# A change to a kernel

A Trainium2 kernel in raw Bass. Each change is traced through the code before it is run; then its result is given, and at the end why.

## The inputs

From the reference program:

~~~python
kernel_name = 'mk_conv_attn_hybrid_d2_conv_nchw256_r4_91917a'
~~~

The reference program's inputs, by name, type and shape:

~~~text
x: float32 [32, 64, 32, 32]
L0_conv_info_w: float32 [16, 64]
L0_conv_info_b: float32 [16]
L0_conv_mask_w: float32 [16, 64]
L0_conv_mask_b: float32 [16]
L0_conv_out_w: float32 [64, 256]
L0_conv_out_b: float32 [64]
L1_attn_Wq: float32 [64, 64]
L1_attn_Wk: float32 [64, 64]
L1_attn_Wv: float32 [64, 64]
L1_attn_Wm: float32 [64, 64]
L1_attn_W1: float32 [128, 128]
L1_attn_W2: float32 [128, 64]
L1_attn_g1: float32 [64]
L1_attn_b1: float32 [64]
L1_attn_g2: float32 [64]
L1_attn_b2: float32 [64]
L1_ffn_gate_w: float32 [64, 8]
L1_ffn_gate_b: float32 [8]
L1_ffn_W1: float32 [8, 64, 128]
L1_ffn_b1: float32 [8, 128]
L1_ffn_W2: float32 [8, 128, 64]
L1_ffn_b2: float32 [8, 64]
~~~

## The kernel

This version passes the check below. Parts that the changes do not touch are left out, as marked.

~~~python
from contextlib import ExitStack
import numpy as np
import concourse.bass as bass
from concourse import mybir
F32 = mybir.dt.float32
F32R = mybir.dt.float32r
I32 = mybir.dt.int32
ALU = mybir.AluOpType
ACT = mybir.ActivationFunctionType
AX_X = mybir.AxisListType.X
P = 128
C = 64
IMGS = 32
T = 1024
PAIRS = IMGS // 2
G = 2
GROUPS = PAIRS // G
CH = 512
NCH = T // CH
TB = T // P
IC = 16
E = 8
HD = 8
HID = 128
EP = E // 2
CH_UNITS = E * NCH
US = G * CH_UNITS
VW = P + 2
LN_EPS = 1e-5
ATT_EPS = 1e-6
LNS = 4
COLS = {}
_at = 0
for _name, _width in [
    ("wim", 64), ("ow", 2 * C), ("center", P), ("wq", P), ("wk", P), ("wv", P),
    ("wm_t", P), ("w1", HID), ("w2_t", HID), ("headmask", P), ("pairavg", P), ("ident", P),
    ("fold", C), ("w2e", E * C), ("gw", 2 * E), ("gb", 2 * TB * E), ("rank", 2 * TB * E), ("cols", 32),
]:
    COLS[_name] = (_at, _width)
    _at += _width
NW = _at
B_IM, B_OUT, G1, B1, G2, B2, B1E, B2E = 0, 1, 2, 3, 4, 5, 8, 16
NREP = 6
NSEL = 2 * EP
NORMS = 2 * TB
FAR = 1e30
HEADS = P // HD
RSQRT_GUESS = float(0x5F3759DF - 0x400000 - 0x80000000)
SCHEDULE = [
# ... lines 50 to 60 left out
CHAIN_STEPS = (1 + LNS) * 11
ROUTER_STEPS = 14
ROUTER = ("gates", "gate_exp", "choose_1", "choose_2", "gate_rows", "first_unit")
assert sum(n for _, n in SCHEDULE) == US
TAIL = sum(n for _, n in SCHEDULE[:[name for name, _ in SCHEDULE].index("first_unit")])
def build(nc, x, wpack, w1e, reps, out):
    xd = x.rearrange("(n two) c t -> n (two c) t", two=2)
    od = out.rearrange("(n two) c t -> n (two c) t", two=2)
    with ExitStack() as ctx:
        def sb(name, shape, dt=F32):
            return ctx.enter_context(nc.sbuf_tensor(name, shape, dt))
        def sem(name):
            return ctx.enter_context(nc.semaphore(name))
        def sems(name):
            return [sem(f"{name}{g}") for g in range(G)]
        W = sb("W", [P, NW])
        X = sb("X", [P, G, T])
        XB = sb("XB", [P, 2, G, T])
        XN = sb("XN", [P, G, T])
        T1 = sb("T1", [P, G, T])
        T2 = sb("T2", [P, G, T])
        BIG = sb("BIG", [P, G, 4, T])
        IM = sb("IM", [P, G, T], F32R)
        XF = sb("XF", [P, 2, G, T])
        CWB = sb("CWB", [P, G, E, T])
        RT = sb("RT", [P, G, 5 * P + NORMS])
        CWR = sb("CWR", [P, G, P])
        gates_hbm = nc.dram_tensor("gates_hbm", (G, 2 * E, T), F32).ap()
        KVM = sb("KVM", [P, G, P])
        KS = sb("KS", [P, G, HEADS])
        RZ = sb("RZ", [P, G, TB, HEADS])
        SM = sb("SM", [P, 4, G, NORMS])
        H = sb("H", [P, 2, 2, CH])
        TM = sb("TM", [P, 2, CH])
        WMC = sb("WMC", [P, P])
        W2C = sb("W2C", [P, C])
        W1G = sb("W1G", [P, HID])
        BH = sb("BH", [P, 1])
        BT = sb("BT", [P, 1])
        W1E = sb("W1E", [P, E, HID])
        B2S = sb("B2S", [P, 2, EP])
        REP = sb("REP", [P, NREP, P], F32R)
        ST = sb("ST", [P, G, 32])
        def psum(name, columns):
            return ctx.enter_context(nc.psum_tensor(name, [P, columns], F32))
        R = [psum(f"R{s}", T) for s in range(G)]
        HP = psum("HP", 2 * CH)
        YC = [psum(f"YC{k}", CH) for k in range(2)]
        def w(name, rows=slice(0, P)):
            a, n = COLS[name]
            return W[rows, a:a + n]
        def col(k, rows=slice(0, P)):
            a = COLS["cols"][0] + k
            return W[rows, a:a + 1]
        raw_reps = BIG[:, 0, 1:3, :].rearrange("p a t -> p (a t)")[:, 0:NREP * P]
        def half(c):
            return slice(c * CH, (c + 1) * CH)
        def token_blocks(c):
            return slice(c * TB // NCH, (c + 1) * TB // NCH)
        def img(k):
            return slice(k * C, (k + 1) * C)
        Q = [BIG[:, s, 0, :] for s in range(G)]
        K = [BIG[:, s, 1, :] for s in range(G)]
        V = [BIG[:, s, 2:4, :].rearrange("p a t -> p (a t)")[:, 0:TB * VW].rearrange("p (j c) -> p j c", c=VW)
             for s in range(G)]
        U = [[BIG[:, s, k, :] for k in range(2)] for s in range(G)]
        HA = [[BIG[:, s, 2 + k, :] for k in range(2)] for s in range(G)]
        w_in = sem("w_in")
        r_in = sem("r_in")
        e_in = sem("e_in")
        b_in = sem("b_in")
        act_prep = sem("act_prep")
        prep_pe = sem("prep_pe")
        prep_done = sem("prep_done")
        x_in = sems("x_in")
# ... lines 136 to 154 left out
        ln_tok = sem("ln_tok")
        ln_back = sem("ln_back")
        xb_part = sem("xb_part")
        xs_done = sem("xs_done")
        msg_norm = sem("msg_norm")
        qk_ps = sem("qk_ps")
        qk_exp = sem("qk_exp")
        qk_min = sem("qk_min")
        qk_done = sem("qk_done")
        v_ps = sem("v_ps")
        v_done = sem("v_done")
        kv_ps = sem("kv_ps")
        kv_done = sem("kv_done")
        den_ps = sem("den_ps")
        den_eps = sem("den_eps")
        den_done = sem("den_done")
        num_ps = sem("num_ps")
        msg_done = sem("msg_done")
        att_ps = sem("att_ps")
# ... lines 174 to 196 left out
        out_done = sems("out_done")
        ones_set = sem("ones_set")
        dve_prep = sem("dve_prep")
        chain = sem("chain")
        router = sem("router")
        def pieces(slots):
            return [(s, c) for s in slots for c in range(NCH)]
        PIECES = pieces(range(G))
        def nth(n, s, c=None):
            if c is None:
                return (n - 1) * G + s + 1
            return ((n - 1) * G + s) * NCH + c + 1
        LAST = NCH - 1
        def unit(u):
            return u // CH_UNITS, u // NCH % E, u % NCH
        def gt(k):
            return RT[:, :, P * k:P * k + P]
        def rows(t):
            return t.rearrange("p g (r e) -> p g r e", e=E)
        def turn(a, b, c, par, parts):
            stages, started, left = {}, None, None
            if c is not None:
                ends, left = parts(None, c, 1 - par)
                stages["finish_1"] = ends.get("finish_1")
            if b is not None:
                ends, started = parts(None, b, par)
                stages["finish_0"] = ends.get("finish_0")
                routing, _ = parts(b, None, 1 - par)
                stages.update((name, routing.get(name)) for name in ROUTER)
            if a is not None:
                dense, _ = parts(a, None, par)
                stages.update((name, f) for name, f in dense.items()
                              if name not in ROUTER and not name.startswith("finish"))
# ... lines 230 to 240 left out
        def turns(eng, parts, apart=0):
            turn(0, None, None, 0, parts)
            turn(1, 0, None, 1, parts)
            with eng.Fori(0, GROUPS // 2 - 1 - apart) as i:
                turn(i * 2 + 2, i * 2 + 1, i * 2, 0, parts)
                turn(i * 2 + 3, i * 2 + 2, i * 2 + 1, 1, parts)
            for a in range(GROUPS - 2 * apart, GROUPS):
                turn(a, a - 1, a - 2, a % 2, parts)
            turn(None, GROUPS - 1, GROUPS - 2, 0, parts)
            turn(None, None, GROUPS - 1, 1, parts)
        def exists(g):
            return not isinstance(g, int) or 0 <= g < GROUPS
        def starting(a):
            return isinstance(a, int) and a == 0
        block = ctx.enter_context(nc.Block())
        @block.sync
        def _(sp):
# ... lines 258 to 267 left out
            def parts(a, b, par):
                def attention_input():
                    for s in range(G):
                        sp.wait_ge(num_ps, nth(a + 1, s, LAST))
                        for k in range(2):
                            sp.dma_start(U[s][k][0:C, :], XN[img(k), s, :]).then_inc(u_in[s], 16)
                def next_input():
                    if isinstance(a, int) and a == GROUPS - 1:
                        return
                    for s in range(G):
                        sp.wait_ge(xs_done, nth(a + 1, s))
                        sp.dma_start(X[:, s, :], xd[a * G + G + s]).then_inc(x_in[s], 16)
                def gate_weights():
                    sp.wait_ge(cwt_done, a + 1)
                    for s in range(G):
                        sp.dma_start(gates_hbm[s].rearrange("r (j t) -> (r j) t", t=P), CWR[:, s, :]).then_inc(cw_out, 16)
                    sp.wait_ge(cw_out, (a + 1) * 16 * G)
                    spread(0)
                def spread(s):
                    for signal, experts in ((cw_first[s], slice(0, 2)), (cw_rest[s], slice(2, E))):
                        for k in range(2):
                            rows = gates_hbm[s, E * k:E * k + E, :][experts]
                            sp.dma_start(CWB[img(k), s, experts, :],
                                         rows.unsqueeze(0).broadcast_to([C, experts.stop - experts.start, T]))\
                                .then_inc(signal, 16)
                def last_weights():
                    if exists(a - 1):
                        sp.wait_ge(comb_done, a * US)
                    spread(1)
                def store(s):
                    sp.wait_ge(acc_done, b * US + (s + 1) * CH_UNITS)
                    sp.dma_start(od[b * G + s], XB[:, 1 - par, s, :]).then_inc(out_done[s], 16)
# ... lines 300 to 305 left out
        def _(pe):
# ... lines 307 to 309 left out
            mm(YC[0][:, P:P + C], w("w2_t"), w("center")[:, 0:C], start=True, stop=True)
            mm(YC[0][:, P + C:P + C + 1], w("w1"), col(B1), start=True, stop=True).then_inc(prep_pe, 1)
            def parts(a, b, par):
                def group_stats():
                    for s in range(G):
                        pe.wait_ge(gn_stat, nth(a + 1, s))
                        if exists(a - 1):
                            pe.wait_ge(lg_done, nth(a, s))
                        mm(R[s][:, 0:2], w("pairavg"), ST[:, s, 12:14], start=True, stop=True).then_inc(gn_avg, 1)
                def info_mask(s):
                    pe.wait_ge(gn_done, nth(a + 1, s))
                    for c in range(NCH):
                        mm(R[s][img(c), half(c)], w("wim"), XN[:, s, half(c)], start=True, stop=True)\
                            .then_inc(im_ps, 1)
                def replicate(n):
                    if n == 0 and starting(a):
                        pe.wait_ge(prep_done, 1)
                        pe.wait_ge(act_prep, 2)
                    for s, c in PIECES:
                        if n == 0:
                            pe.wait_ge(hl_done, nth(a + 1, s, c))
                            if exists(a - 1):
                                pe.wait_ge(cwt_done, a)
                        elif n % 3 == 1:
                            pe.wait_ge(ir_done, nth(a * 2 + n // 3 + 1, s, c))
                        else:
                            pe.wait_ge(prod_done, nth(a * 4 + (n + 1) // 3 + n // 3, s, c))
                        mm(R[s][:, half(c)], REP[:, n, :], IM[:, s, half(c)], start=True, stop=True).then_inc(rep_ps, 1)
                def conv_out():
                    for s, c in PIECES:
                        pe.wait_ge(prod_done, nth(a * 4 + 4, s, c))
                        for h in range(2):
                            for k in range(2):
                                last = mm(R[s][img(k), half(c)], w("ow")[:, C * h:C * h + C],
                                          BIG[:, s, 2 * k + h, half(c)], start=(h == 0), stop=(h == 1))
                        last.then_inc(oc_ps, 1)
                def blocks(c):
                    return range(c * TB // NCH, (c + 1) * TB // NCH)
                def tokens(s, c, src):
                    for j in blocks(c):
                        last = nc.tensor.transpose(R[s][:, P * j:P * j + P], src[:, s, P * j:P * j + P], w("ident"))
                    return last
                def centre_1():
                    for s, c in PIECES:
                        pe.wait_ge(x1_done, nth(a + 1, s, c))
                        by_token(s, c, X, w("center")).then_inc(ln_ps, 1)
                def features(k, slots=range(G)):
                    for s, c in pieces(slots):
                        pe.wait_ge(ln_tok, nth(a * LNS + k, s, c))
                        tokens(s, c, T1).then_inc(ln_back, 1)
                def query():
                    for s, c in PIECES:
                        pe.wait_ge(xb_part, nth(a + 1, s, c))
                        mm(R[s][:, half(c)], w("wq"), XN[:, s, half(c)], start=True, stop=True).then_inc(qk_ps, 1)
                def by_token(s, c, src, weights):
                    for j in blocks(c):
                        last = mm(R[s][:, P * j:P * j + P], src[:, s, P * j:P * j + P], weights,
                                  start=True, stop=True)
                    return last
                def key():
                    for s, c in PIECES:
                        pe.wait_ge(qk_done, nth(a * 2 + 1, s, c))
                        by_token(s, c, XN, w("wk")).then_inc(qk_ps, 1)
                def value():
                    for s, c in PIECES:
                        pe.wait_ge(qk_done, nth(a * 2 + 2, s, c))
                        by_token(s, c, XN, w("wv")).then_inc(v_ps, 1)
                def key_value():
                    for s in range(G):
                        pe.wait_ge(v_done, nth(a + 1, s, LAST))
                        pe.wait_ge(ones_set, nth(a + 1, s))
                        for j in range(TB):
                            last = mm(R[s][:, 0:VW], K[s][:, P * j:P * j + P], V[s][:, j, :],
                                      start=(j == 0), stop=(j == TB - 1))
                        last.then_inc(kv_ps, 1)
                def denominator():
                    for s in range(G):
                        pe.wait_ge(kv_done, nth(a + 1, s))
                        for j in range(TB):
                            last = mm(R[s][:, HEADS * j:HEADS * j + HEADS], Q[s][:, P * j:P * j + P], KS[:, s, :],
                                      start=True, stop=True)
                        last.then_inc(den_ps, 1)
                def numerator():
                    for s, c in PIECES:
                        if c == 0:
                            pe.wait_ge(den_eps, nth(a + 1, s))
                        for j in blocks(c):
                            last = mm(R[s][:, P * j:P * j + P], Q[s][:, P * j:P * j + P], KVM[:, s, :],
                                      start=True, stop=True)
                        last.then_inc(num_ps, 1)
                def attended():
                    for s, c in PIECES:
                        pe.wait_ge(msg_done, nth(a + 1, s, c))
                        tokens(s, c, T2).then_inc(att_ps, 1)
                def message():
                    for s, c in PIECES:
                        pe.wait_ge(att_done, nth(a + 1, s, c))
                        by_token(s, c, T1, WMC[:, :]).then_inc(ln_ps, 1)
                def hidden(k):
                    for s, c in PIECES:
                        if k == 0:
                            pe.wait_ge(u_in[s], a * 32 + 32)
                            pe.wait_ge(msg_norm, nth(a + 1, s, c))
                        else:
                            pe.wait_ge(h_done, nth(a * 2 + 1, s, c))
                        mm(R[s][:, half(c)], W1G[:, :], U[s][k][:, half(c)], start=True, stop=True)\
                            .then_inc(h_ps, 1)
                def hidden_out():
                    for s, c in PIECES:
                        pe.wait_ge(h_done, nth(a * 2 + 2, s, c))
                        for k in range(2):
                            last = mm(R[s][img(k), half(c)], W2C[:, :], HA[s][k][:, half(c)],
                                      start=True, stop=True)
                        last.then_inc(y2_ps, 1)
                def tokens_3():
                    for s, c in PIECES:
                        pe.wait_ge(y2_done, nth(a + 1, s, c))
                        tokens(s, c, T1).then_inc(ln_ps, 1)
                def centre_4():
                    for s, c in PIECES:
                        pe.wait_ge(x2_done, nth(a + 1, s, c))
                        by_token(s, c, XB[:, par, :, :], w("center")).then_inc(ln_ps, 1)
                def gates():
                    for s, c in PIECES:
                        pe.wait_ge(xf_done, nth(a + 1, s, c))
                        for j in blocks(c):
                            last = mm(R[s][:, 2 * E * j:2 * E * (j + 1)], XF[:, par, s, P * j:P * j + P], w("gw"),
                                      start=True, stop=True)
                        if c == LAST:
                            last.then_inc(gate_ps, 1)
                def gate_rows():
                    pe.wait_ge(cw_done, a + 1)
                    if exists(a + 1):
                        pe.wait_ge(im_act, nth(a + 2, G - 1, LAST))
                    for s in range(G):
                        last = nc.tensor.transpose(R[s][:, 0:P], RT[:, s, 0:P], w("ident"))
                    last.then_inc(cwt_ps, 1)
                def hidden_layers(g, p, u):
                    s, e, c = unit(u)
                    if u == 0:
                        if starting(g):
                            pe.wait_ge(e_in, 16)
                        pe.wait_ge(xf_done, nth(g + 1, G - 1, LAST))
                    for k in range(2):
                        last = mm(HP[:, half(k)], W1E[img(k), e, :], XF[img(k), p, s, half(c)], start=True, stop=True)
                    last.then_inc(l1_ps, 1)
                def expert(u):
                    s, e, c = unit(u)
                    pe.wait_ge(gelu_done, b * US + u + 1)
                    if u + 1 < US:
                        hidden_layers(b, 1 - par, u + 1)
                    if u >= 2 or exists(b - 1):
                        pe.wait_ge(comb_done, b * US + u - 1)
                    for k in range(2):
                        last = mm(YC[u % 2][img(k), :], w("w2e")[:, C * e:C * e + C], H[:, u % 2, k, :],
                                  start=True, stop=True)
                    last.then_inc(y_ps, 1)
                return {
                    "group_stats": group_stats, "info_mask_0": lambda: info_mask(0), "info_mask_1": lambda: info_mask(1),
                    "info_0": lambda: replicate(0), "low_0": lambda: replicate(1),
                    "high_0": lambda: replicate(2), "info_1": lambda: replicate(3),
                    "low_1": lambda: replicate(4), "high_1": lambda: replicate(5),
                    "conv_out": conv_out, "centre_1": centre_1,
                    "features_1": lambda: features(1),
                    "query": query, "key": key, "value": value, "key_value": key_value,
                    "denominator": denominator, "numerator": numerator, "attended": attended,
                    "message": message, "features_2": lambda: features(2),
                    "hidden_0": lambda: hidden(0), "hidden_1": lambda: hidden(1),
                    "hidden_out": hidden_out, "tokens_3": tokens_3,
                    "features_3": lambda: features(3), "centre_4": centre_4,
                    "features_4_0": lambda: features(4, (0,)), "features_4_1": lambda: features(4, (1,)), "gates": gates, "gate_rows": gate_rows,
                    "first_unit": lambda: hidden_layers(a, par, 0),
                }, expert
            turns(pe, parts)
        @block.scalar
        def _(act):
            f = nc.scalar.activation
            act.wait_ge(w_in, 16)
            f(BT[:, :], col(B_IM), ACT.Copy, scale=0.5).then_inc(act_prep, 1)
            act.wait_ge(r_in, 16)
            f(REP[:, :, :], raw_reps.rearrange("p (n c) -> p n c", c=P), ACT.Copy).then_inc(act_prep, 1)
            act.wait_ge(act_prep, 1)
            def parts(a, b, par):
                def info_mask(s):
                    for c in range(NCH):
                        act.wait_ge(im_ps, nth(a + 1, s, c))
                        info, mask = slice(C * c, C * c + 32), slice(C * c + 32, C * c + 64)
                        f(T1[0:32, s, half(c)], R[s][info, half(c)], ACT.Relu, bias=col(B_IM, info))
                        f(T1[32:64, s, half(c)], R[s][mask, half(c)], ACT.Tanh, bias=BT[mask, :], scale=0.5)\
                            .then_inc(im_act, 1)
                def info(k):
                    for s, c in PIECES:
                        act.wait_ge(rep_ps, nth(a * NREP + 3 * k + 1, s, c))
                        f(T2[:, s, half(c)], R[s][:, half(c)], ACT.Copy).then_inc(ir_done, 1)
                def conv_out():
                    for s, c in PIECES:
                        act.wait_ge(oc_ps, nth(a + 1, s, c))
                        f(T1[:, s, half(c)], R[s][:, half(c)], ACT.Relu, bias=col(B_OUT), scale=0.5).then_inc(oc_act, 1)
                def square(k):
                    for s, c in PIECES:
                        act.wait_ge(ln_ps, nth(a * LNS + k, s, c))
                        f(T2[:, s, half(c)], R[s][:, half(c)], ACT.Square).then_inc(ln_sq, 1)
                def features_1():
                    for s, c in PIECES:
                        act.wait_ge(ln_back, nth(a * LNS + 1, s, c))
                        f(XN[:, s, half(c)], R[s][:, half(c)], ACT.Copy)
                        if c == 0 and exists(a - 2):
                            act.wait_ge(out_done[s], a * 16 - 16)
                        f(XB[:, par, s, half(c)], R[s][:, half(c)], ACT.Identity, bias=col(B2)).then_inc(xb_part, 1)
                def message_norm():
                    for s, c in PIECES:
                        act.wait_ge(ln_back, nth(a * LNS + 2, s, c))
                        f(U[s][0][C:P, half(c)], R[s][img(0), half(c)], ACT.Copy)
                        f(U[s][1][C:P, half(c)], R[s][img(1), half(c)], ACT.Copy).then_inc(msg_norm, 1)
                def features_4(s):
                    copy_out(ln_back, a * LNS + 4, XF[:, par, :, :], xf_done, (s,))
                def copy_out(ready, n, dst, done, slots=range(G)):
                    for s, c in pieces(slots):
                        act.wait_ge(ready, nth(n, s, c))
                        f(dst[:, s, half(c)], R[s][:, half(c)], ACT.Copy).then_inc(done, 1)
                def exponential(n):
                    for s, c in PIECES:
                        act.wait_ge(qk_ps, nth(a * 2 + n, s, c))
                        f(T1[:, s, half(c)], R[s][:, half(c)], ACT.Exp).then_inc(qk_exp, 1)
                def value():
                    for s, c in PIECES:
                        act.wait_ge(v_ps, nth(a + 1, s, c))
                        f(V[s][:, token_blocks(c), 0:P], R[s][:, half(c)].rearrange("p (j c) -> p j c", c=P),
                          ACT.Copy).then_inc(v_done, 1)
                def hidden(k):
                    for s, c in PIECES:
                        act.wait_ge(h_ps, nth(a * 2 + k + 1, s, c))
                        f(HA[s][k][:, half(c)], R[s][:, half(c)], ACT.Relu, bias=BH[:, :]).then_inc(h_done, 1)
                def exponential_of_gates():
                    act.wait_ge(lg_shifted, a + 1)
                    f(gt(1), gt(0), ACT.Exp).then_inc(gate_exp, 1)
                def gelu(g, u):
                    e = unit(u)[1]
                    act.wait_ge(l1_ps, g * US + u + 1)
                    f(H[:, u % 2, :, :].rearrange("p k t -> p (k t)"), HP[:, :], ACT.Gelu, bias=col(B1E + e))\
                        .then_inc(gelu_done, 1)
                def expert(u):
                    if u + 1 < US:
                        gelu(b, u + 1)
                return {
                    "info_mask_0": lambda: info_mask(0), "info_mask_1": lambda: info_mask(1), "info_0": lambda: info(0), "info_1": lambda: info(1),
                    "conv_out": conv_out, "centre_1": lambda: square(1), "features_1": features_1,
                    "query": lambda: exponential(1), "key": lambda: exponential(2), "value": value,
                    "attended": lambda: copy_out(att_ps, a + 1, T1, att_done),
                    "message": lambda: square(2),
                    "features_2": message_norm,
                    "hidden_0": lambda: hidden(0), "hidden_1": lambda: hidden(1),
                    "hidden_out": lambda: copy_out(y2_ps, a + 1, T1, y2_done),
                    "tokens_3": lambda: square(3), "centre_4": lambda: square(4),
                    "features_4_0": lambda: features_4(0), "features_4_1": lambda: features_4(1),
                    "gate_exp": exponential_of_gates, "first_unit": lambda: gelu(a, 0),
                }, expert
            turns(act, parts)
        @block.gpsimd
        def _(pool):
            def parts(a, b, par):
                def residual():
                    for s in range(G):
                        pool.wait_ge(xb_part, nth(a + 1, s, LAST))
                        nc.gpsimd.tensor_tensor(XB[:, par, s, :], XB[:, par, s, :], X[:, s, :], ALU.add)\
                            .then_inc(xs_done, 1)
                def expert(u):
                    s, e, c = unit(u)
                    pool.wait_ge(comb_done, b * US + u + 1)
                    acc = XB[:, 1 - par, s, half(c)]
                    nc.gpsimd.tensor_tensor(acc, TM[:, u % 2, :], acc, ALU.add).then_inc(acc_done, 1)
                return {"features_1": residual}, expert
            turns(pool, parts)
        @block.vector
        def _(dve):
            v = nc.vector
            def prepare():
                dve.wait_ge(w_in, 16)
                v.tensor_scalar(W1G[:, :], w("w1"), col(G1), None, ALU.mult).then_inc(dve_prep, 1)
                dve.wait_ge(prep_pe, 1)
                v.tensor_copy(WMC[:, :], YC[0][:, 0:P]).then_inc(dve_prep, 1)
                v.tensor_copy(W2C[:, :], YC[0][:, P:P + C]).then_inc(dve_prep, 1)
                v.tensor_copy(BH[:, :], YC[0][:, P + C:P + C + 1]).then_inc(dve_prep, 1)
                dve.wait_ge(dve_prep, 4)
                v.memset(ST[:, 0, 30:31], 0.0).then_inc(prep_done, 1)
            def parts(a, b, par):
                steps = {chain: 0, router: 0}
                def link(ins, signal=chain, per_group=CHAIN_STEPS):
                    steps[signal] += 1
                    ins.then_inc(signal, 1)
                    dve.wait_ge(signal, a * per_group + steps[signal])
                def router_link(ins):
                    link(ins, router, ROUTER_STEPS)
                def rsqrt(n):
                    hz, t, y = (SM[:, k, :, 0:n] for k in (1, 2, 3))
                    link(v.tensor_scalar(y.bitcast(I32), hz.bitcast(I32), -0.5, RSQRT_GUESS, ALU.mult, ALU.add))
                    for _ in range(3):
                        link(v.tensor_tensor(t, y, y, ALU.mult))
                        link(v.tensor_tensor(t, t, hz, ALU.mult))
                        link(v.scalar_tensor_tensor(out=y, in0=t, scalar=-1.5, in1=y, op0=ALU.add, op1=ALU.mult))
                def channel_stats():
                    for s in range(G):
                        dve.wait_ge(x_in[s], a * 16 + 16)
                        for c in range(NCH):
                            ins = v.bn_stats(ST[:, s, 6 * c:6 * c + 6], X[:, s, half(c)])
                        ins.then_inc(gn_part, 1)
                    for s in range(G):
                        dve.wait_ge(gn_part, nth(a + 1, s))
                        v.memset(ST[:, s, 31:32], 0.0)
                        v.bn_aggr(ST[:, s, 12:14], ST[:, s, 0:12]).then_inc(gn_stat, 1)
                    if starting(a):
                        prepare()
                def group_stats():
# ... lines 623 to 627 left out
                    for s in range(G):
                        dve.wait_ge(gn_dev, nth(a + 1, s))
                        v.scalar_tensor_tensor(out=SM[:, 0, s, 0:1], in0=ST[:, s, 14:15], scalar=ST[:, s, 14:15],
                                               in1=R[s][:, 1:2], op0=ALU.mult, op1=ALU.add).then_inc(gn_var, 1)
                    dve.wait_ge(gn_var, nth(a + 1, G - 1))
                    link(v.tensor_scalar(SM[:, 1, :, 0:1], SM[:, 0, :, 0:1], LN_EPS, 0.5, ALU.add, ALU.mult))
                    rsqrt(1)
                def group_norm():
                    for s in range(G):
                        if exists(a - 1):
                            dve.wait_ge(u_in[s], a * 32)
                        v.tensor_scalar(XN[:, s, :], X[:, s, :], R[s][:, 0:1], SM[:, 3, s, 0:1],
                                        ALU.subtract, ALU.mult).then_inc(gn_done, 1)
                def info_mask(s):
                    for c in range(NCH):
                        dve.wait_ge(im_act, nth(a + 1, s, c))
                        high = IM[0:C, s, half(c)]
                        v.tensor_copy(high, T1[0:C, s, half(c)]).then_inc(hl_high, 1)
                        dve.wait_ge(hl_high, nth(a + 1, s, c))
                        v.tensor_tensor(IM[C:P, s, half(c)], T1[0:C, s, half(c)], high.bitcast(F32),
                                        ALU.subtract).then_inc(hl_done, 1)
                def product(k, h):
                    for s, c in PIECES:
                        if h == 0:
                            dve.wait_ge(ir_done, nth(a * 2 + k + 1, s, c))
                        dve.wait_ge(rep_ps, nth(a * NREP + 3 * k + h + 2, s, c))
                        v.scalar_tensor_tensor(out=BIG[:, s, 2 * k + h, half(c)], in0=R[s][:, half(c)], scalar=1.0,
                                               in1=T2[:, s, half(c)], op0=ALU.add, op1=ALU.mult)\
                            .then_inc(prod_done, 1)
                def conv_out():
                    for s, c in PIECES:
                        dve.wait_ge(oc_act, nth(a + 1, s, c))
                        v.tensor_tensor(X[:, s, half(c)], X[:, s, half(c)], T1[:, s, half(c)], ALU.add)\
                            .then_inc(x1_done, 1)
                        if c == LAST:
                            v.memset(V[s][:, :, P:VW], 1.0).then_inc(ones_set, 1)
                def norms(t):
                    return t.rearrange("p (n c) -> p n c", c=C)
                def some_norms(c):
                    return slice(c * NORMS // NCH, (c + 1) * NORMS // NCH)
                def squares(k):
                    for s, c in PIECES:
                        dve.wait_ge(ln_sq, nth(a * LNS + k, s, c))
                        v.reduce_sum(SM[:, 0, s, some_norms(c)], norms(T2[:, s, half(c)]), AX_X).then_inc(ln_stat, 1)
                def rstd(k):
                    dve.wait_ge(ln_stat, nth(a * LNS + k, G - 1, LAST))
                    link(v.tensor_scalar(SM[:, 1, :, :], SM[:, 0, :, :], 0.5 / C, 0.5 * LN_EPS,
                                         ALU.mult, ALU.add))
                    rsqrt(NORMS)
                def scale(s):
                    for c in range(NCH):
                        v.tensor_tensor(norms(T1[:, s, half(c)]), norms(R[s][:, half(c)]),
                                        SM[:, 3, s, some_norms(c)].unsqueeze(2)
                                        .broadcast_to([P, NORMS // NCH, C]), ALU.mult).then_inc(ln_tok, 1)
                def elu_plus_one(n, dst):
                    for s, c in PIECES:
                        dve.wait_ge(qk_exp, nth(a * 2 + n, s, c))
                        v.tensor_scalar(T1[:, s, half(c)], T1[:, s, half(c)], 1.0, None, ALU.min).then_inc(qk_min, 1)
                    for s, c in PIECES:
                        dve.wait_ge(qk_min, nth(a * 2 + n, s, c))
                        v.scalar_tensor_tensor(out=dst[s][:, half(c)], in0=R[s][:, half(c)], scalar=0.0, in1=T1[:, s, half(c)],
                                               op0=ALU.max, op1=ALU.add).then_inc(qk_done, 1)
                def key_value():
                    for s in range(G):
                        dve.wait_ge(kv_ps, nth(a + 1, s))
                        v.tensor_tensor(KVM[:, s, :], R[s][:, 0:P], w("headmask"), ALU.mult)
                        v.tensor_scalar(KS[:, s, :], w("headmask").rearrange("p (h d) -> p h d", d=HD)[:, :, 0],
                                        R[s][:, P:P + 1], None, ALU.mult)\
                            .then_inc(kv_done, 1)
                def denominator():
                    for s in range(G):
                        dve.wait_ge(den_ps, nth(a + 1, s))
                        v.tensor_scalar(RZ[:, s, :, :], R[s][:, 0:TB * HEADS].rearrange("p (j h) -> p j h", h=HEADS),
                                        ATT_EPS, None, ALU.add).then_inc(den_eps, 1)
                    for s in range(G):
                        dve.wait_ge(den_eps, nth(a + 1, s))
                        v.reciprocal(RZ[:, s, :, :], RZ[:, s, :, :]).then_inc(den_done, 1)
                def numerator():
                    for s, c in PIECES:
                        if c == 0:
                            dve.wait_ge(den_done, nth(a + 1, s))
                        dve.wait_ge(num_ps, nth(a + 1, s, c))
                        v.tensor_tensor(T2[:, s, half(c)].rearrange("p (h d) -> p h d", d=HD),
                                        R[s][:, half(c)].rearrange("p (h d) -> p h d", d=HD),
                                        RZ[:, s, token_blocks(c), :].rearrange("p j h -> p (j h)").unsqueeze(2)
                                        .broadcast_to([P, TB * HEADS // NCH, HD]), ALU.mult).then_inc(msg_done, 1)
                def features_3():
                    for s, c in PIECES:
                        if c == 0:
                            dve.wait_ge(xs_done, nth(a + 1, s))
                        dve.wait_ge(ln_back, nth(a * LNS + 3, s, c))
                        v.scalar_tensor_tensor(out=XB[:, par, s, half(c)], in0=R[s][:, half(c)], scalar=col(G2),
                                               in1=XB[:, par, s, half(c)], op0=ALU.mult, op1=ALU.add)\
                            .then_inc(x2_done, 1)
                best = RT[:, :, 5 * P:5 * P + NORMS]
                def per_token(t):
                    return t.unsqueeze(3).broadcast_to([P, G, 2 * TB, E])
                def first_largest(values, chosen):
                    router_link(v.scalar_tensor_tensor(out=chosen, in0=values, scalar=0.0, op0=ALU.is_equal, op1=ALU.mult,
                                                in1=w("rank").unsqueeze(1).broadcast_to([P, G, P])))
                    router_link(v.reduce_max(best, rows(chosen), AX_X))
                    router_link(v.tensor_tensor(rows(chosen), rows(chosen), per_token(best), ALU.is_equal))
                def below_largest(t):
                    router_link(v.reduce_max(best, rows(t), AX_X))
                    return v.tensor_tensor(rows(t), rows(t), per_token(best), ALU.subtract)
                def gates():
                    for s in range(G):
                        dve.wait_ge(gate_ps, nth(a + 1, s))
                        v.tensor_tensor(RT[:, s, 0:P], R[s][:, 0:P], w("gb"), ALU.add).then_inc(lg_done, 1)
                    dve.wait_ge(lg_done, nth(a + 1, G - 1))
                    below_largest(gt(0)).then_inc(lg_shifted, 1)
                def choose_1():
                    dve.wait_ge(lg_shifted, a + 1)
                    first_largest(gt(0), gt(2))
                    router_link(v.scalar_tensor_tensor(out=gt(3), in0=gt(2), scalar=-FAR, in1=gt(0),
                                                op0=ALU.mult, op1=ALU.add))
# ... lines 744 to 759 left out
                def gate_rows():
                    assert steps[router] == ROUTER_STEPS
                    dve.wait_ge(cwt_ps, a + 1)
                    for s in range(G):
                        if exists(a - 1):
                            dve.wait_ge(cw_out, a * 16 * G)
                        ins = v.tensor_copy(CWR[:, s, :], R[s][:, 0:P])
                    ins.then_inc(cwt_done, 1)
                def expert(u):
                    s, e, c = unit(u)
                    if u == 0 and starting(b):
                        dve.wait_ge(b_in, 64)
                    if u >= 2 or exists(b - 1):
                        dve.wait_ge(acc_done, b * US + u - 1)
                    dve.wait_ge(y_ps, b * US + u + 1)
                    if e < 3 and e != 1 and c == 0:
                        dve.wait_ge(cw_rest[s] if e else cw_first[s], b * 32 + 32)
                    v.scalar_tensor_tensor(out=TM[:, u % 2, :], in0=YC[u % 2][:, :], scalar=B2S[:, e % 2, e // 2:e // 2 + 1], in1=CWB[:, s, e, half(c)],
                                           op0=ALU.add, op1=ALU.mult).then_inc(comb_done, 1)
                return {
                    "channel_stats": channel_stats, "group_stats": group_stats, "group_norm": group_norm,
                    "info_mask_0": lambda: info_mask(0), "info_mask_1": lambda: info_mask(1),
                    "low_0": lambda: product(0, 0), "high_0": lambda: product(0, 1),
                    "low_1": lambda: product(1, 0), "high_1": lambda: product(1, 1),
                    "conv_out": conv_out,
                    "centre_1": lambda: squares(1), "rstd_1": lambda: rstd(1), "norm_1_0": lambda: scale(0), "norm_1_1": lambda: scale(1),
                    "query": lambda: elu_plus_one(1, Q), "key": lambda: elu_plus_one(2, K),
                    "key_value": key_value, "denominator": denominator, "numerator": numerator,
                    "message": lambda: squares(2), "rstd_2": lambda: rstd(2), "norm_2_0": lambda: scale(0), "norm_2_1": lambda: scale(1),
                    "tokens_3": lambda: squares(3), "rstd_3": lambda: rstd(3), "norm_3_0": lambda: scale(0), "norm_3_1": lambda: scale(1),
                    "features_3": features_3,
                    "centre_4": lambda: squares(4), "rstd_4": lambda: rstd(4), "norm_4_0": lambda: scale(0), "norm_4_1": lambda: scale(1),
                    "gates": gates,
                    "choose_1": choose_1, "choose_2": choose_2, "gate_rows": gate_rows,
                }, expert
            turns(dve, parts)
def kernel(**inputs):
# ... lines 797 to 800 left out
    def put(name, a, rows=0, at=0):
        a = np.atleast_2d(a)
        c = COLS[name][0] + at
        wp[rows:rows + a.shape[0], c:c + a.shape[1]] = a
    info, mask, ow = f("L0_conv_info_w"), f("L0_conv_mask_w"), f("L0_conv_out_w")
# ... lines 806 to 834 left out
    put("gb", np.broadcast_to(np.tile(f("L1_ffn_gate_b"), 2 * TB), (P, 2 * TB * E)))
    put("rank", np.broadcast_to(np.tile(np.arange(E, 0, -1, dtype=np.float32), 2 * TB), (P, 2 * TB * E)))
# ... lines 837 to 855 left out
    aps = [nc.dram_tensor(n, a.shape, F32, kind="ExternalInput").ap() for n, a in arrays.items()]
    out = nc.dram_tensor("out", (IMGS, C, T), F32, kind="ExternalOutput").ap()
# ... lines 858 to 861 left out
~~~

## The check

Each version is built for the chip and then run in the instruction-level simulator with its race detector on. The run must end, and the outputs must be finite and agree with the reference within bounds. A version can fail by a data race, a semaphore race, a deadlock, NaN or inf, wrong values, a read of memory that it has not written, or a refusal by the build. The simulator fills memory that was never written with NaN and refuses most reads of bytes that still belong to an earlier tile. The race detector takes semaphore waits and drains, with what follows from them, as order. Queue order serves between TensorE's matmuls and transposes, except in the row-tile case below; on another engine it does not order a compute instruction's write after an earlier compute instruction's read, whatever the distance. It also counts as data races, when nothing orders them, two engines on one PSUM bank and 32-partition quadrant, reads included; two matmuls from different row tiles of one tiling mode into one bank and quadrant; and two Pool instructions in which different Q7 cores both read or both write the same 16 partitions, the cores being counted from each operand's start partition. A wait on an engine's compute instruction covers its earlier compute instructions. Most reads of SBUF or PSUM bytes last written under another tensor's name are refused, padding included.

## Change 1, to the kernel above

~~~diff
--- before.py
+++ after.py
@@ -25,7 +25,7 @@
 EP = E // 2
 CH_UNITS = E * NCH
 US = G * CH_UNITS
-VW = P + 2
+VW = C + 2
 LN_EPS = 1e-5
 ATT_EPS = 1e-6
 LNS = 4
@@ -121,8 +121,16 @@
             return slice(k * C, (k + 1) * C)
         Q = [BIG[:, s, 0, :] for s in range(G)]
         K = [BIG[:, s, 1, :] for s in range(G)]
-        V = [BIG[:, s, 2:4, :].rearrange("p a t -> p (a t)")[:, 0:TB * VW].rearrange("p (j c) -> p j c", c=VW)
+        V = [BIG[:, s, 2:4, :].rearrange("p a t -> p (a t)")[:, 0:TB * 2 * VW].rearrange("p (j k c) -> p j k c", k=2, c=VW)
              for s in range(G)]
+        KEYS, VALUES = 0, 1
+        def keyval_ps_view(s, which):
+            return R[s][:, :].rearrange("p (k n t) -> p n k t", k=2, n=2)[:, which, :, :]
+        def by_image(t):
+            return t.rearrange("p (k t) -> p k t", k=2)
+        def keys_of_block(s, j, k):
+            first = CH * (j // (TB // NCH)) + CH // 2 * k + C * (j % (TB // NCH))
+            return K[s][:, first:first + C]
         U = [[BIG[:, s, k, :] for k in range(2)] for s in range(G)]
         HA = [[BIG[:, s, 2 + k, :] for k in range(2)] for s in range(G)]
         w_in = sem("w_in")
@@ -161,7 +169,10 @@
         qk_exp = sem("qk_exp")
         qk_min = sem("qk_min")
         qk_done = sem("qk_done")
-        v_ps = sem("v_ps")
+        keyval_ps = sem("keyval_ps")
+        k_exp = sem("k_exp")
+        k_min = sem("k_min")
+        k_done = sem("k_done")
         v_done = sem("v_done")
         kv_ps = sem("kv_ps")
         kv_done = sem("kv_done")
@@ -206,6 +217,8 @@
             if c is None:
                 return (n - 1) * G + s + 1
             return ((n - 1) * G + s) * NCH + c + 1
+        def chunkwise(n, s, c):
+            return ((n - 1) * NCH + c) * G + s + 1
         LAST = NCH - 1
         def unit(u):
             return u // CH_UNITS, u // NCH % E, u % NCH
@@ -366,21 +379,30 @@
                         last = mm(R[s][:, P * j:P * j + P], src[:, s, P * j:P * j + P], weights,
                                   start=True, stop=True)
                     return last
-                def key():
-                    for s, c in PIECES:
-                        pe.wait_ge(qk_done, nth(a * 2 + 1, s, c))
-                        by_token(s, c, XN, w("wk")).then_inc(qk_ps, 1)
-                def value():
-                    for s, c in PIECES:
-                        pe.wait_ge(qk_done, nth(a * 2 + 2, s, c))
-                        by_token(s, c, XN, w("wv")).then_inc(v_ps, 1)
+                def keys_values(c):
+                    a0, n0 = COLS["wk"]
+                    weights = W[:, a0:a0 + 2 * n0].rearrange("p (n k c) -> p n k c", n=2, k=2)
+                    for s in range(G):
+                        if c == 0:
+                            pe.wait_ge(qk_done, nth(a + 1, s, LAST))
+                        else:
+                            pe.wait_ge(k_done, chunkwise(a + 1, s, c - 1))
+                            pe.wait_ge(v_done, chunkwise(a + 1, s, c - 1))
+                        for i, j in enumerate(blocks(c)):
+                            for k in range(2):
+                                last = mm(R[s][:, half(k)].rearrange("p (n t) -> p n t", n=2)[:, :, C * i:C * i + C],
+                                          XN[img(k), s, P * j:P * j + P], weights[img(k), :, k, :],
+                                          start=True, stop=True)
+                        last.then_inc(keyval_ps, 1)
                 def key_value():
                     for s in range(G):
-                        pe.wait_ge(v_done, nth(a + 1, s, LAST))
+                        pe.wait_ge(k_done, chunkwise(a + 1, s, LAST))
+                        pe.wait_ge(v_done, chunkwise(a + 1, s, LAST))
                         pe.wait_ge(ones_set, nth(a + 1, s))
                         for j in range(TB):
-                            last = mm(R[s][:, 0:VW], K[s][:, P * j:P * j + P], V[s][:, j, :],
-                                      start=(j == 0), stop=(j == TB - 1))
+                            for k in range(2):
+                                last = mm(R[s][img(k), 0:C + 1], keys_of_block(s, j, k), V[s][:, j, k, 0:C + 1],
+                                          start=(j == 0), stop=(j == TB - 1))
                         last.then_inc(kv_ps, 1)
                 def denominator():
                     for s in range(G):
@@ -471,7 +493,7 @@
                     "low_1": lambda: replicate(4), "high_1": lambda: replicate(5),
                     "conv_out": conv_out, "centre_1": centre_1,
                     "features_1": lambda: features(1),
-                    "query": query, "key": key, "value": value, "key_value": key_value,
+                    "query": query, "key": lambda: keys_values(0), "value": lambda: keys_values(1), "key_value": key_value,
                     "denominator": denominator, "numerator": numerator, "attended": attended,
                     "message": message, "features_2": lambda: features(2),
                     "hidden_0": lambda: hidden(0), "hidden_1": lambda: hidden(1),
@@ -527,14 +549,16 @@
                     for s, c in pieces(slots):
                         act.wait_ge(ready, nth(n, s, c))
                         f(dst[:, s, half(c)], R[s][:, half(c)], ACT.Copy).then_inc(done, 1)
-                def exponential(n):
-                    for s, c in PIECES:
-                        act.wait_ge(qk_ps, nth(a * 2 + n, s, c))
+                def query():
+                    for s, c in PIECES:
+                        act.wait_ge(qk_ps, nth(a + 1, s, c))
                         f(T1[:, s, half(c)], R[s][:, half(c)], ACT.Exp).then_inc(qk_exp, 1)
-                def value():
-                    for s, c in PIECES:
-                        act.wait_ge(v_ps, nth(a + 1, s, c))
-                        f(V[s][:, token_blocks(c), 0:P], R[s][:, half(c)].rearrange("p (j c) -> p j c", c=P),
+                def keys_values(c):
+                    for s in range(G):
+                        act.wait_ge(keyval_ps, chunkwise(a + 1, s, c))
+                        f(by_image(T1[:, s, half(c)]), keyval_ps_view(s, KEYS), ACT.Exp).then_inc(k_exp, 1)
+                        f(V[s][:, token_blocks(c), :, 0:C].rearrange("p j k c -> p k j c"),
+                          keyval_ps_view(s, VALUES).rearrange("p k (j c) -> p k j c", c=C),
                           ACT.Copy).then_inc(v_done, 1)
                 def hidden(k):
                     for s, c in PIECES:
@@ -554,7 +578,7 @@
                 return {
                     "info_mask_0": lambda: info_mask(0), "info_mask_1": lambda: info_mask(1), "info_0": lambda: info(0), "info_1": lambda: info(1),
                     "conv_out": conv_out, "centre_1": lambda: square(1), "features_1": features_1,
-                    "query": lambda: exponential(1), "key": lambda: exponential(2), "value": value,
+                    "query": query, "key": lambda: keys_values(0), "value": lambda: keys_values(1),
                     "attended": lambda: copy_out(att_ps, a + 1, T1, att_done),
                     "message": lambda: square(2),
                     "features_2": message_norm,
@@ -660,7 +684,7 @@
                         v.tensor_tensor(X[:, s, half(c)], X[:, s, half(c)], T1[:, s, half(c)], ALU.add)\
                             .then_inc(x1_done, 1)
                         if c == LAST:
-                            v.memset(V[s][:, :, P:VW], 1.0).then_inc(ones_set, 1)
+                            v.memset(V[s][:, :, :, C:VW], 1.0).then_inc(ones_set, 1)
                 def norms(t):
                     return t.rearrange("p (n c) -> p n c", c=C)
                 def some_norms(c):
@@ -679,20 +703,31 @@
                         v.tensor_tensor(norms(T1[:, s, half(c)]), norms(R[s][:, half(c)]),
                                         SM[:, 3, s, some_norms(c)].unsqueeze(2)
                                         .broadcast_to([P, NORMS // NCH, C]), ALU.mult).then_inc(ln_tok, 1)
-                def elu_plus_one(n, dst):
-                    for s, c in PIECES:
-                        dve.wait_ge(qk_exp, nth(a * 2 + n, s, c))
+                def query():
+                    for s, c in PIECES:
+                        dve.wait_ge(qk_exp, nth(a + 1, s, c))
                         v.tensor_scalar(T1[:, s, half(c)], T1[:, s, half(c)], 1.0, None, ALU.min).then_inc(qk_min, 1)
                     for s, c in PIECES:
-                        dve.wait_ge(qk_min, nth(a * 2 + n, s, c))
-                        v.scalar_tensor_tensor(out=dst[s][:, half(c)], in0=R[s][:, half(c)], scalar=0.0, in1=T1[:, s, half(c)],
+                        dve.wait_ge(qk_min, nth(a + 1, s, c))
+                        v.scalar_tensor_tensor(out=Q[s][:, half(c)], in0=R[s][:, half(c)], scalar=0.0, in1=T1[:, s, half(c)],
                                                op0=ALU.max, op1=ALU.add).then_inc(qk_done, 1)
+                def keys(c):
+                    for s in range(G):
+                        dve.wait_ge(k_exp, chunkwise(a + 1, s, c))
+                        v.tensor_scalar(T1[:, s, half(c)], T1[:, s, half(c)], 1.0, None, ALU.min).then_inc(k_min, 1)
+                    for s in range(G):
+                        dve.wait_ge(k_min, chunkwise(a + 1, s, c))
+                        dve.wait_ge(v_done, chunkwise(a + 1, s, c))
+                        v.scalar_tensor_tensor(out=by_image(K[s][:, half(c)]), in0=keyval_ps_view(s, KEYS), scalar=0.0,
+                                               in1=by_image(T1[:, s, half(c)]),
+                                               op0=ALU.max, op1=ALU.add).then_inc(k_done, 1)
                 def key_value():
                     for s in range(G):
                         dve.wait_ge(kv_ps, nth(a + 1, s))
-                        v.tensor_tensor(KVM[:, s, :], R[s][:, 0:P], w("headmask"), ALU.mult)
+                        v.tensor_tensor(KVM[:, s, :].rearrange("p (k c) -> p k c", k=2), R[s][:, 0:C].unsqueeze(1).broadcast_to([P, 2, C]),
+                                        w("headmask").rearrange("p (k c) -> p k c", k=2), ALU.mult)
                         v.tensor_scalar(KS[:, s, :], w("headmask").rearrange("p (h d) -> p h d", d=HD)[:, :, 0],
-                                        R[s][:, P:P + 1], None, ALU.mult)\
+                                        R[s][:, C:C + 1], None, ALU.mult)\
                             .then_inc(kv_done, 1)
                 def denominator():
                     for s in range(G):
@@ -783,7 +818,7 @@
                     "low_1": lambda: product(1, 0), "high_1": lambda: product(1, 1),
                     "conv_out": conv_out,
                     "centre_1": lambda: squares(1), "rstd_1": lambda: rstd(1), "norm_1_0": lambda: scale(0), "norm_1_1": lambda: scale(1),
-                    "query": lambda: elu_plus_one(1, Q), "key": lambda: elu_plus_one(2, K),
+                    "query": query, "key": lambda: keys(0), "value": lambda: keys(1),
                     "key_value": key_value, "denominator": denominator, "numerator": numerator,
                     "message": lambda: squares(2), "rstd_2": lambda: rstd(2), "norm_2_0": lambda: scale(0), "norm_2_1": lambda: scale(1),
                     "tokens_3": lambda: squares(3), "rstd_3": lambda: rstd(3), "norm_3_0": lambda: scale(0), "norm_3_1": lambda: scale(1),
~~~

### Trace

1. The hunks, in order.
- `VW` goes from 130 to 66.
- `V[s]` becomes [128, 8, 2, 66] in `BIG[:, s, 2:4]`; new views `keyval_ps_view`, `by_image`, `keys_of_block`.
- `v_ps` is removed; `keyval_ps`, `k_exp`, `k_min`, `k_done` are added.
- `chunkwise(n, s, c)` counts chunk-major.
- PE: `keys_values(c)` replaces `key` and `value`, with 64-row matmuls into both banks of `R[s]`; `key_value` writes `R[s][img(k), 0:65]`.
- PE stage table: "key" is chunk 0, "value" is chunk 1.
- ACT: `query` counts `qk_ps` once per group; `keys_values` does an Exp into `T1` and a Copy into `V`.
- ACT stage table.
- DVE: the ones memset covers `V[..., 64:66]`.
- DVE: `query`, `keys(c)`, and `key_value` reading `R[s][:, 0:64]` and column 64.
- DVE stage table gains "value".

Part of the body of `turn`, and `SCHEDULE`, are left out; the passing counts on `qk_done` and `v_done` show the order query, key, value, key_value.

2. Layout. Does everything land where it is read? `V` takes 8·2·66 = 1056 of 2048 columns. The PE output for image k is `R[s][:, half(k)]` split as (n t), t = 256, block i at 64i: keys at 512k + 64i, values at 512k + 256 + 64i. `keyval_ps_view` splits 1024 as k=2, n=2, t=256, which gives the same offsets. `weights` spans wk and wv, adjacent in `COLS`; `weights[img(k), :, k, :]` is the diagonal 64×64 block of each, 128 moving columns in all. This equals the old product if wk and wv are block-diagonal; their packing in `kernel` is left out. `K[s][:, half(c)]` holds image k at 512c + 256k + 64i. `keys_of_block`: j=0,k=0 gives 0; j=3,k=1 gives 256+192 = 448; j=7,k=1 gives 512+256+192 = 960, ending at 1024. These agree.

3. Semaphore counts. `qk_ps`, `qk_exp`, `qk_min`, `qk_done` now rise 4 per group, and `nth(a+1, s, c)` = (2a+s)·2+c+1. `keys_values(0)` waits `qk_done` ≥ 2 and 4 at a=0, ≥ 30 and 32 at a=7: both chunks of slot s read out. `chunkwise(a+1, s, c)` = (2a+c)·2+s+1: a=0 gives 1, 2 for c=0 and 3, 4 for c=1; a=3 gives 13 to 16; a=7 gives 29 to 32. Each of `keyval_ps`, `k_exp`, `k_min`, `k_done`, `v_done` is raised by one engine in the order (c0,s0), (c0,s1), (c1,s0), (c1,s1). No printed user of the old `a * 2` counts on these remains. Every wait on these names an increment from an earlier stage, an upstream engine or an earlier instruction of the same engine, so no cycle appears.

4. PE `keys_values`: row tiles. k=0 operands start at partition 0, k=1 at partition 64, so these are different row tiles. Do they share a bank? `R[s]` is 1024 fp32 columns, two banks; k=0 writes `half(0)`, k=1 writes `half(1)`. Different banks. For c=1, bank k is again written by row tile k, behind the `k_done` and `v_done` waits. The other slot uses `R[1]`, other banks. `hidden_layers` also uses 64-row tiles but writes `HP`. Against the earlier full-array `query` matmuls into `R[s]`: `qk_done` follows `qk_min`, `qk_exp`, `qk_ps`, so those have completed. Against the later `key_value` matmuls: `k_done` follows `k_exp` and `keyval_ps`, raised by the last matmul; a wait on it covers the earlier ones.

5. Written bits. Every `keys_values` matmul has `start=True, stop=True`. The Trainium skill, "PSUM — Partial Sum Buffer", states that such a matmul clears bits and not data, over the bank and only the quadrants written. Blocks i=0..3 therefore keep their data. The output is two runs of 64 columns inside one bank, fp32. In `key_value`, two groups are open in bank 0: k=0 on partitions 0–63, k=1 on 64–127. Does the start at j=0,k=1 clear the bits of k=0? It writes quadrants 2 and 3 only, and the same page calls groups in different quadrants independent. Both sums survive. Both use all 128 rows, so they are column tiles, ordered by the queue.

6. Two engines on `R[s]`. ACT Exp and ACT Copy read both banks after `keyval_ps`. DVE reads the keys of both banks in `keys(c)`. Can ACT's Copy overlap it? `dve.wait_ge(v_done, chunkwise(a + 1, s, c))` stands before the read, and covers the Exp as well. PE rewrites for c=1 only after `k_done` and `v_done` of c=0. `key_value` on PE waits for both at `LAST`. DVE `key_value` reads after `kv_ps`; `denominator` waits on `kv_done`, raised by the last of DVE's two reads.

7. `T1`. ACT's Exp at c=0 writes `T1[:, s, half(0)]`, last read by DVE `query` for (s,0). Chain: `qk_done` (s,LAST), PE, `keyval_ps`, ACT. At c=1, `half(1)` was last read at (s,1), covered by the same chain. DVE's min waits on `k_exp`; its read of the min result waits on `k_min`. The next writer, `attended`, follows `att_ps`, which is downstream of `kv_ps` and so of `k_done`.

8. `V` and `K`. The memset writes columns 64:66 of each of the 16 rows after `oc_act`, hence after PE's `conv_out` reads of `BIG[:, s, 2:4]`; with `c == LAST` that covers both chunks of slot s. ACT writes columns 0:64 of blocks 0–3, then 4–7, disjoint from the ones. PE reads 0:65 after `ones_set` and `v_done` at `LAST`, which covers c=0's Copy. `K` is written whole by the two `keys` calls before `k_done` at `LAST`. All under the name `BIG`. `HA` and `U` overwrite these later; `u_in` DMAs wait on `num_ps`, after the `key_value` matmuls through `kv_done`.

9. DVE `key_value`. It reads `R[s][:, 0:64]` and `[:, 64:65]`, all written on 128 partitions by the two groups. The broadcast repeats the 64 columns for k=0,1; `headmask` must zero the off-image half. The old code relied on it to remove cross-image products in the full 128×128 result, and `KS` reads it as 16 heads of 8, so the masked result is the same. Column 64 holds the key sum for channel p of its image. One PSUM tensor input, fp32, and the step-0 dimension is on a read. The ACT Copy output is [128, 2, 4, 64] with steps 66, 132, 1, within the four-dimensional operand layout of the Trainium skill, "SBUF — State Buffer".

10. Legality of the odd width. The moving operand has 65 fp32 columns, output ≤ 512. The Trainium skill does not say that a plain fp32 matmul needs an even count; the pairing rule concerns narrow transposes. This stays a small risk of refusal, as does the strided matmul output.

11. Weighing. No fault follows from the printed lines. The riskiest new access is DVE's PSUM read of the keys beside ACT's Copy of the values in the same banks, closed by `dve.wait_ge(v_done, chunkwise(a + 1, s, c))`; next is the row-tile pair, closed by `half(k)`. Residual risks, ranked: a build refusal of the strided or 65-column matmul, then a row-tile race. The version is expected to pass.

Verdict before the run: it passes the check (chance of passing: 80 in 100).

### Result

The version passed the check. It also gave the right result on a Trainium2 chip.

## Why change 1 passed

A near version failed with a data race:

~~~text
PsumBankConflict: PSUM bank conflict (core 0): DVE READ(R1) and the earlier Activation READ(R1) both use PSUM bank 2, partitions 0-31, and nothing orders them: the earlier instruction is Activation instruction #42 and engine DVE is only synchronized with Activation instructions through #41.
Prior Instruction I-3346 : ACT Activation out=[dt.float32@BIG_set+6144:[[8192, 128], [66, 2], [132, 4], [1, 64]]] in=[dt.float32@R1_set+256:[[1024, 128], [512, 2], [1, 256]], 0, 1, 0] func=ActivationFunctionType.Copy  update:S[v_done]++1
[cut]
~~~

From that version to this one:

~~~diff
--- before.py
+++ after.py
@@ -718,4 +718,5 @@
                     for s in range(G):
                         dve.wait_ge(k_min, chunkwise(a + 1, s, c))
+                        dve.wait_ge(v_done, chunkwise(a + 1, s, c))
                         v.scalar_tensor_tensor(out=by_image(K[s][:, half(c)]), in0=keyval_ps_view(s, KEYS), scalar=0.0,
                                                in1=by_image(T1[:, s, half(c)]),
~~~

The change puts keys and values into the same two banks of `R[s]`: keys at 512k, values at 512k + 256. ScalarE reads them twice after `keyval_ps`, an Exp that raises `k_exp` and then a Copy that raises `v_done`. VectorE reads the keys again in `keys(c)` through `in0=keyval_ps_view(s, KEYS)`. For slot 1 its chain `k_min`, `k_exp` reaches only the Exp, so that slot's Copy could still be reading; slot 0's Copy precedes slot 1's Exp, on which the first loop of `keys(c)` has already waited.

The rule is in the check and in the Trainium skill, "PSUM — Partial Sum Buffer": two engines on one bank and quadrant collide, reads included, even at disjoint columns. Message and page agree.

The near version lacks `dve.wait_ge(v_done, chunkwise(a + 1, s, c))`. Its message names the prior instruction as I-3346, the Copy with `update:S[v_done]++1`, reading `R1_set+256`, the values view. It is Activation instruction #42, and DVE is synchronized only through #41, likely the Exp issued just before. The DVE reader is cut from the message and is likely the `scalar_tensor_tensor` in `keys(c)`. With the wait, that read follows the Copy.

Before the change, VectorE read the keys after `qk_min`, and the values reached `R[s]` only after `qk_done`, so no second ScalarE read overlapped. The near version on a chip: not run.

The trace in hindsight. Step 6 decided it: it named the `v_done` wait before VectorE's read of the keys, the line whose absence fails the near version.

Steps 1, 2 and 9 rested on left-out lines: the stage order in `turn` and `SCHEDULE`, block-diagonal wk and wv, and the contents of `headmask`. The right result bears these out. The build accepted the 65-column and the strided matmul outputs doubted in step 10, and the chip run gave right values with them. The row-tile pair of step 4, split by `half(k)`, raised no race.

To carry over. When a change packs two results into the same PSUM banks and ScalarE and VectorE both read them, check that the second engine waits on the first engine's last read of that bank, not only on the instruction whose data it needs.
